# A change to a kernel

A Trainium2 kernel in raw Bass. Each change is traced through the code before it is run; then its result is given, and at the end why.

## The inputs

From the reference program:

~~~python
kernel_name = 'mk_adaln_ffn_d1_seqx_r8_489a11'
~~~

The reference program's inputs, by name, type and shape:

~~~text
x: float32 [8, 128, 256]
cond_2048: float32 [8, 256]
L0_cond_ada_w: float32 [256, 1536]
L0_cond_ada_b: float32 [1536]
L0_cond_qkv_w: float32 [256, 6144]
L0_cond_qkv_b: float32 [6144]
L0_cond_out_w: float32 [2048, 256]
L0_cond_out_b: float32 [256]
L0_cond_ffn_w1: float32 [256, 1024]
L0_cond_ffn_b1: float32 [1024]
L0_cond_ffn_w2: float32 [1024, 256]
L0_cond_ffn_b2: float32 [256]
L0_ffn_W_fc: float32 [1024, 256]
L0_ffn_W_proj: float32 [256, 1024]
~~~

## The kernel

This version passes the check below. Parts that the changes do not touch are left out, as marked.

~~~python
from contextlib import ExitStack
import concourse.bass as bass
from concourse import mybir
F32 = mybir.dt.float32
F32R = mybir.dt.float32r
BF16 = mybir.dt.bfloat16
ALU = mybir.AluOpType
ACT = mybir.ActivationFunctionType
AX = mybir.AxisListType
P = 128
B = 8
D = 256
KD = D // P
H = 16
HG = 4
NG = H // HG
SQ = 4
NQ = B // SQ
TQ = SQ * P
HID = 1024
NC = HID // P
UG = NQ * HG
NU = NG * UG
# ... lines 24 to 29 left out
SHIFT1, SCALE1, GATE1, SHIFT2, SCALE2, GATE2 = (KD * n for n in range(6))
# ... lines 31 to 36 left out
BQ, BK, BV, BS, BO, BY = 0, 1, 2, 3, 4, 6
def adaln_block(nc, x, cond, ada_w, ada_b, qkv_w, qkv_b, out_w, out_b, ffn_w1, ffn_b1, ffn_w2, ffn_b2,
                w_fc, w_proj, out):
    ctx = ExitStack()
    with ctx:
# ... lines 42 to 45 left out
        xt = sb("xt", [P, B, D])
        xr = sb("xr", [P, B, D])
        yT = sb("yT", [P, KD, B * P])
        xfull = sb("xfull", [P, KD, TQ])
        x_hi = sb("x_hi", [P, KD, B * P], F32R)
        x_lo = sb("x_lo", [P, KD, B * P], F32R)
        raw_qk = sb("raw_qk", [P, 2 * KD, HG * P])
        raw_v = sb("raw_v", [P, KD, HG * P])
        raw_o = sb("raw_o", [P, HG, D])
        raw_w2 = sb("raw_w2", [P, NC * D // 2])
# ... lines 56 to 59 left out
        wo_hi = sb("wo_hi", [P, HG, D], F32R)
        wo_lo = sb("wo_lo", [P, HG, D], F32R)
        w1_hi = sb("w1_hi", [P, KD * HID], F32R)
        w1_lo = sb("w1_lo", [P, KD * HID], F32R)
        w2_hi = sb("w2_hi", [P, NC * D], F32R)
        w2_lo = sb("w2_lo", [P, NC * D], F32R)
# ... lines 66 to 74 left out
        probT = sb("probT", [P, SQ, P])
# ... lines 76 to 82 left out
        PIECE = 2 * D
# ... lines 84 to 89 left out
        t_scale = sb("t_scale", [P, NS], BF16)
        t_thr = sb("t_thr", [P, NS])
        t_w = sb("t_w", [P, NG, 2 * PIECE], BF16)
# ... lines 93 to 97 left out
        neg_half = sb("neg_half", [P, SQ])
# ... lines 99 to 102 left out
        scratch = sb("scratch", [P, SQ])
# ... lines 104 to 109 left out
        crow, arow, brow = rows[0:B, 0:D], rows[0:NA, D:D + P], rows[0:NBIAS - NA, D + P:D + 2 * P]
        ada_w1 = hbuf[:, :, :]
        ada_w2 = xr[:, :, :].rearrange("p (k a) d -> p k (a d)", k=KD)
# ... lines 113 to 117 left out
        w1_chunks, wv_chunks, wo_chunks = (
            tuple(t.rearrange("p (c t) -> p c t", t=TQ) for t in (hi, lo)) for hi, lo in (
                (w1_hi[:, :], w1_lo[:, :]),
# ... lines 121 to 124 left out
        bank = [ctx.enter_context(nc.psum_tensor(f"bank{n}", [P, TQ], F32)) for n in range(8)]
# ... lines 126 to 130 left out
        zeroed, ident_set, half_set = sem("zeroed"), sem("ident_set"), sem("half_set")
# ... lines 132 to 135 left out
        mod_a, mod_d, xs_hi, xs_lo = sem("mod_a"), sem("mod_d"), sem("xs_hi"), sem("xs_lo")
# ... lines 137 to 139 left out
        q_mm, k_mm, s_mm, t_mm, v_mm, pv_mm, out_mm = (
            sem(n) for n in ("q_mm", "k_mm", "s_mm", "t_mm", "v_mm", "pv_mm", "out_mm"))
        q_done, k_done, exp_done, p_done, v_done, o_h, o_l = (
            sem(n) for n in ("q_done", "k_done", "exp_done", "p_done", "v_done", "o_h", "o_l"))
        max_done, nb_done, rinv_done, y_acc = (sem(n) for n in ("max_done", "nb_done", "rinv_done", "y_acc"))
        norm_done = sem("norm_done")
        t_cast, t_summed, t_scaled, t_thrd, t_cmp, t_q, t_done = (
            sem(n) for n in ("t_cast", "t_summed", "t_scaled", "t_thrd", "t_cmp", "t_q", "t_done"))
        gated, gt_mm, xr_done, xrt_mm, xrT_done = (
            sem(n) for n in ("gated", "gt_mm", "xr_done", "xrt_mm", "xrT_done"))
        f1_mm, gelu_done, h_h, h_l, f2_mm, f2_gated, x3_done = (
            sem(n) for n in ("f1_mm", "gelu_done", "h_h", "h_l", "f2_mm", "f2_gated", "x3_done"))
        wt_mm, w1T_done, w2T_done = sem("wt_mm"), sem("w1T_done"), sem("w2T_done")
        relu_done, scaled, last_done = sem("relu_done"), sem("scaled"), sem("last_done")
        z_mm, r_done, r_h, r_l, sq_done, sq_sum, sum_mm, y3_mm, fin = (
            sem(n) for n in ("z_mm", "r_done", "r_h", "r_l", "sq_done", "sq_sum", "sum_mm", "y3_mm", "fin"))
        ones_set, root_done, rms_done, eps_set = sem("ones_set"), sem("root_done"), sem("rms_done"), sem("eps_set")
        block = ctx.enter_context(nc.Block())
        qkv_v = qkv_w.rearrange("(k p) (s g n) -> g s p k n", p=P, s=3, g=NG)
        out_v = out_w.rearrange("(g a p) d -> g p a d", g=NG, a=HG)
        w2_v = ffn_w2.rearrange("(n c p) d -> n p c d", n=2, p=P)
# ... lines 161 to 167 stand in the diff
        V_FIRST = (BV, BO, BO + 1, BY)
        def v_count(G, j, n):
            return UG * G + SQ + 2 * {1: 0, 2: 1, 5: 2, 6: 3}[j] + n + 1
        def group_units(G, js, last=False):
            for j in js:
                g, jj = (G, j) if j < UG else (G + 1, j - UG)
                vs = V_AT.get(jj, ())
                if last and jj in (5, 6):
                    vs = ()
                yield g, jj, vs, not (last and jj == UG - 1)
        def cols(quad, s=None):
            return slice(quad * TQ, (quad + 1) * TQ) if s is None else slice((quad * SQ + s) * P, (quad * SQ + s + 1) * P)
        def head_output(i):
            return (o2_hi, o2_lo) if isinstance(i, int) and i == NU - 2 else (o_hi, o_lo)
# ... lines 182 to 188 left out
        def _(sp):
# ... lines 190 to 192 left out
            sp.dma_start(ada_w1, ada_w[:, 0:2 * D].rearrange("(k p) n -> p k n", p=P)).then_inc(ada1_in, 16)
# ... lines 194 to 199 left out
            sp.dma_start(ada_w2, ada_w[:, 2 * D:6 * D].rearrange("(k p) n -> p k n", p=P)).then_inc(ada2_in, 16)
# ... lines 201 to 204 left out
            with sp.Fori(0, NG - 1) as G:
# ... lines 206 to 222 left out
            sp.wait_ge(wqk_l, HG * NG)
# ... lines 224 to 226 left out
            for b in (0, 1, 2, 3, 4, 5, 7):
# ... lines 228 to 231 left out
                sp.dma_start(out[b], xr[:, b, :]).then_inc(out_done_dma, 16)
            sp.wait_ge(out_done_dma, 16 * B)
        @block.gpsimd
        def _(pool):
            nc.gpsimd.memset(ident[:, :], 0.0).then_inc(zeroed, 1)
            nc.gpsimd.memset(neg_half[:, :], -0.5).then_inc(half_set, 1)
# ... lines 238 to 251 left out
            def w1_lo_part(n):
                s = slice(n * TQ, (n + 1) * TQ)
                lo_part(w1_lo[:, s], raw_w1[:, s], w1_hi[:, s], w1_h, n + 1, w1_l)
            def w2_lo_part(n):
                s, r = slice(n * TQ, (n + 1) * TQ), slice(n % 2 * TQ, (n % 2 + 1) * TQ)
                lo_part(w2_lo[:, s], raw_w2[:, r], w2_hi[:, s], w2_h, n + 1, w2_l)
            def rstd_of(e):
# ... lines 259 to 261 left out
                if e == 0:
                    pool.wait_ge(half_set, 1)
                pool.wait_ge(ve_done, e + 1)
                nc.gpsimd.tensor_tensor(rstd[:, s], var_eps[:, s], neg_half[:, :], ALU.pow).then_inc(rstd_done, 1)
            def normalise(i, j):
                pool.wait_ge(rinv_done, i + 1)
                e = prob[:, j % 2, :, :]
                nc.gpsimd.tensor_tensor(e, e, rinv[:, j % 2, :].unsqueeze(2).broadcast_to([P, SQ, P]),
                                        ALU.mult).then_inc(norm_done, 1)
            def ternary_signs(G):
                pool.wait_ge(t_cmp, 2 * G + 2)
                nc.gpsimd.tensor_tensor(t_up[:, :], t_up[:, :], t_dn[:, :], ALU.subtract).then_inc(t_q, 1)
            def ternary_values(G):
                pool.wait_ge(t_q, G + 1)
                dst = t_w[:, G, :] if isinstance(G, int) else t_w[:, bass.ds(G, 1), :].rearrange("p g n -> p (g n)")
                nc.gpsimd.tensor_tensor(dst.rearrange("p (s c) -> p s c", c=GROUP),
                                        t_up[:, :].rearrange("p (s c) -> p s c", c=GROUP),
                                        t_scale[:, :].unsqueeze(2).broadcast_to([P, NS, GROUP]), ALU.mult).then_inc(t_done, 1)
            def unit(G, j, last=False):
                normalise(UG * G + j, j)
                if j == 0:
                    wqk_lo_part(3, HG * G + 4)
                if j == 1:
                    wo_lo_part(0, 2 * G + 1)
# ... lines 286 to 298 stand in the diff
                        wv_lo_part(k, KD * G + KD + k + 1)
                if j == 5:
                    wqk_lo_part(0, HG * G + HG + 1)
                    wqk_lo_part(1, HG * G + HG + 2)
                if j == 6:
                    wqk_lo_part(2, HG * G + HG + 3)
            rstd_of(0)
            rstd_of(1)
            wqk_lo_part(0, 1)
            for k in range(KD):
                wv_lo_part(k, k + 1)
            for a in range(1, 3):
                wqk_lo_part(a, a + 1)
            for j in range(2):
                unit(0, j)
            with pool.Fori(0, NG - 1) as G:
                for g, j, _, _ in group_units(G, range(2, UG + 2)):
                    unit(g, j)
                    if j == 0:
                        ternary_signs(G)
                    if j == 1:
# ... lines 320 to 327 stand in the diff
            nc.gpsimd.tensor_tensor(xr[:, B - 1, :], h2[:, 1, 0:D], xt[:, B - 1, :], ALU.add).then_inc(last_done, 1)
        @block.scalar
        def _(act):
            def hi_part(hi, raw, hi_sem):
                nc.scalar.activation(hi, raw, ACT.Copy).then_inc(hi_sem, 1)
            def wkeep_v(k, loaded):
                act.wait_ge(wv_in, loaded)
                hi_part(wv_hi[:, k, :], raw_v[:, k, :], wv_h)
            def wqk_hi_part(a, loaded):
                act.wait_ge(wqk_in, loaded)
# ... lines 338 to 341 left out
            def modulate(e, shift, scale, src):
                quad = e % NQ
                act.wait_ge(xt_done, e + 1)
                act.wait_ge(ada_ready, 1 if e < NQ else 2)
                if e >= 1:
                    act.wait_ge(xs_lo, KD * e)
                for s in range(SQ):
                    b = quad * SQ + s
                    m = nc.scalar.activation(xfull[:, 0, s * P:(s + 1) * P], src[0][:, s * P:(s + 1) * P], ACT.Identity,
                                             bias=ada[:, shift, b:b + 1], scale=ada[:, scale, b:b + 1])
                m.then_inc(mod_a, 1)
                act.wait_ge(mod_a, e + 1)
                hi_part(x_hi[:, 0, cols(quad)], xfull[:, 0, :], xs_hi)
                act.wait_ge(mod_d, e + 1)
                hi_part(x_hi[:, 1, cols(quad)], xfull[:, 1, :], xs_hi)
# ... lines 357 to 360 left out
            def keep_v(b, count, src=BV):
                act.wait_ge(v_mm, count)
                nc.scalar.activation(vals[:, b, :], bank[src][:, :], ACT.Copy).then_inc(v_done, 1)
            def keep_q(G, j):
                biased_hi(qT[:, :], bank[BQ][:, :], HG * G + QB + j % HG, q_mm, UG * G + j + 1, q_done)
            def o_hi_part(G, j):
                biased_hi(head_output(UG * G + j)[0][:, :], bank[BO][:, :], HG * G + VB + j % HG, pv_mm, UG * G + j + 1, o_h)
            def before(G, j):
                return (G, j - 1) if j else (G - 1, UG - 1)
            def copy_xrT(quad, src):
                act.wait_ge(xrt_mm, quad + 1)
                for c in range(KD):
                    m = nc.scalar.activation(yT[:, c, cols(quad)], src[c][:, :], ACT.Copy)
                m.then_inc(xrT_done, 1)
# ... lines 375 to 382 stand in the diff
                                             bias=nbias[:, j % 2, s:s + 1], scale=SCALE,
                                             accum_out=rowsum[:, j % 2, s:s + 1])
                e.then_inc(exp_done, 1)
                if more:
                    G1, j1 = (G, j + 1) if j < UG - 1 else (G + 1, 0)
                    keep_q(G1, j1)
                if j == 0:
                    wqk_hi_part(3, 32 * G + 32)
                if j == 1:
                    wo_hi_part(0, 16 * G + 16)
                if j == 2:
                    wo_hi_part(1, 16 * G + 16)
                if not last:
                    if j == 2:
                        act.wait_ge(tern_in, 32 * G + 32)
                        nc.scalar.activation(t_bf[:, :], t_raw[:, :, :].rearrange("p a b -> p (a b)"), ACT.Copy).then_inc(t_cast, 1)
# ... lines 399 to 406 left out
                else:
                    if j == 2:
                        act.wait_ge(tern_in, 32 * NG)
                        nc.scalar.activation(t_bf[:, :], t_raw[:, :, :].rearrange("p a b -> p (a b)"), ACT.Copy).then_inc(t_cast, 1)
                    if j in W2_AT and j != UG - 1:
                        w2_hi_part(W2_AT[j])
                    for n in W1_AT.get(j, ()):
                        act.wait_ge(w1_in, 16)
                        s = slice(n * TQ, (n + 1) * TQ)
# ... lines 416 to 425 stand in the diff
                    keep_v(vs[1], v_count(G, j, 1), BQ)
            act.wait_ge(small_t, 1)
            nc.scalar.activation(condT[:, :, :], bank[7][:, 0:KD * B].rearrange("p (k b) -> p k b", k=KD), ACT.Copy).then_inc(small_cp, 1)
            act.wait_ge(small_t, 2)
            nc.scalar.activation(bias[:, 0:NA], bank[6][:, 0:NA], ACT.Copy).then_inc(small_cp, 1)
            wqk_hi_part(0, 32)
            modulate(0, SHIFT1, SCALE1, bank[0:2])
            for k in range(KD):
                wkeep_v(k, 16)
            act.wait_ge(small_t, 3)
            nc.scalar.activation(bias[:, NA:NBIAS], bank[4][:, 0:NBIAS - NA], ACT.Copy).then_inc(small_cp, 1)
# ... lines 437 to 439 left out
            modulate(1, SHIFT1, SCALE1, bank[6:8])
            keep_v(0, 1)
            wqk_hi_part(2, 32)
            unit(0, 0, (), True)
            for b in range(1, SQ):
                keep_v(b, b + 1, V_FIRST[b])
            unit(0, 1, V_AT[1], True)
            with act.Fori(0, NG - 1) as G:
                for g, j, vs, more in group_units(G, range(2, UG + 2)):
                    unit(g, j, vs, more)
# ... lines 450 to 455 stand in the diff
                n = NC * quad + c
                act.wait_ge(f1_mm, n + 1)
                if n >= 2:
                    act.wait_ge(h_l, n - 1)
                nc.scalar.activation(hbuf[:, n % 2, :], bank[n % 2][:, :], ACT.Gelu,
                                     bias=bias[:, F1B + c:F1B + c + 1]).then_inc(gelu_done, 1)
                act.wait_ge(gelu_done, n + 1)
                hi_part(hid_hi[:, c, :], hbuf[:, n % 2, :], h_h)
            def x3_hi(quad):
                for k in range(KD):
                    act.wait_ge(x3_done, KD * quad + k + 1)
# ... lines 467 to 472 stand in the diff
            nc.scalar.activation(ones[:, :], neg_half[:, 0:2], ACT.Copy, scale=-2.0).then_inc(ones_set, 1)
            for c in range(NC):
                ffn1_gelu(1, c)
                if c == 3:
                    x3_hi(0)
            act.wait_ge(half_set, 1)
            nc.scalar.activation(scratch[:, :], neg_half[:, :], ACT.Sqrt, scale=-2.0)
            def relu_of(quad, c):
                n = NC * quad + c
# ... lines 482 to 485 left out
            def square_root(quad):
# ... lines 487 to 489 left out
                nc.scalar.activation(root[:, q], bank[(BY, 0)[quad]][:, 0:2 * SQ].rearrange("p (s x) -> p s x", x=2)[:, :, 0],
                                     ACT.Sqrt, scale=1.0 / HID, bias=rms_eps[:, :]).then_inc(root_done, 1)
# ... lines 492 to 497 left out
            def ternary_hidden(quad, c, between=None):
# ... lines 499 to 501 left out
                if between:
                    between()
# ... lines 504 to 511 left out
            for c in range(NC):
                if c + 1 < NC:
                    relu_of(0, c + 1)
                ternary_hidden(0, c, between=(lambda: x3_hi(1)) if c == NC - 1 else None)
# ... lines 516 to 527 left out
            nc.scalar.activation(h2[:, 1, 0:D], bank[Y3[B - 1]][:, 0:D], ACT.Copy, scale=rms[:, B - 1:B]).then_inc(scaled, 1)
            act.wait_ge(fin, B - 1)
            act.dma_start(out[B - 2], xr[:, B - 2, :]).then_inc(out_done_dma, 16)
        @block.vector
        def _(dve):
# ... lines 533 to 544 left out
            def normalise(e, src):
                quad = e % NQ
                dve.wait_ge(mv_done, e + 1)
                dve.wait_ge(rstd_done, e + 1)
                if e:
                    dve.wait_ge(xt_done, e)
                if e == NQ:
                    dve.wait_ge(w1_l, 4)
                xn_e = xn if e < NQ else xn2
                for s in range(SQ):
                    n = e * SQ + s
                    m = nc.vector.tensor_scalar(xn_e[:, s, :], src[:, quad * SQ + s, :], mv[:, n, 0:1], rstd[:, n:n + 1],
                                                ALU.subtract, ALU.mult)
                m.then_inc(xn_done, 1)
            def modulate(e, shift, scale, src, between=None):
                quad = e % NQ
                dve.wait_ge(xt_done, e + 1)
                dve.wait_ge(ada_ready, 1 if e < NQ else 2)
                if e:
                    dve.wait_ge(xs_lo, KD * e)
                for s in range(SQ):
                    b = quad * SQ + s
                    m = nc.vector.tensor_scalar(xfull[:, 1, s * P:(s + 1) * P], src[1][:, s * P:(s + 1) * P],
                                                ada[:, scale + 1, b:b + 1], ada[:, shift + 1, b:b + 1], ALU.mult, ALU.add)
                m.then_inc(mod_d, 1)
                if between:
                    between()
                dve.wait_ge(mod_d, e + 1)
                split_lo(quad, KD * e)
            def split_lo(quad, count):
                for k in range(KD):
                    dve.wait_ge(xs_hi, count + k + 1)
                    nc.vector.tensor_tensor(x_lo[:, k, cols(quad)], xfull[:, k, :], x_hi[:, k, cols(quad)].bitcast(F32),
                                            ALU.subtract).then_inc(xs_lo, 1)
# ... lines 579 to 581 left out
            def keep_p(i):
                dve.wait_ge(t_mm, i + 1)
                nc.vector.tensor_copy(probT[:, :, :].rearrange("p s t -> p (s t)"), bank[BV][:, :]).then_inc(p_done, 1)
# ... lines 585 to 587 left out
            def o_lo_part(G, j):
                hi, lo = head_output(UG * G + j)
                dve.wait_ge(o_h, UG * G + j + 1)
                nc.vector.scalar_tensor_tensor(out=lo[:, :], in0=bank[BO][:, :], scalar=bias[:, bass.ds(HG * G + VB + j % HG, 1)],
                                               in1=hi[:, :].bitcast(F32), op0=ALU.add, op1=ALU.subtract).then_inc(o_l, 1)
            def before(G, j, n):
                return (G, j - n) if j >= n else (G - 1, UG + j - n)
            def accumulate(i, G, quad, last=False):
                dve.wait_ge(out_mm, i + 1)
                dve.wait_ge(y_acc, NQ * G + quad + 1)
                for c in range(KD):
                    y = yT[:, c, cols(quad)]
                    if last:
                        m = nc.vector.scalar_tensor_tensor(out=y, in0=bank[BY + c][:, :], scalar=bias[:, OB + c:OB + c + 1], in1=y,
                                                           op0=ALU.add, op1=ALU.add)
                    else:
                        m = nc.vector.tensor_tensor(y, bank[BY + c][:, :], y, ALU.add)
                m.then_inc(y_acc, 1)
                if last:
                    dve.wait_ge(y_acc, NQ * G + quad + 2)
                    for c in range(KD):
                        y = yT[:, c, cols(quad)].rearrange("p (s t) -> p s t", s=SQ)
                        m = nc.vector.tensor_tensor(y, y, seq_scale(GATE1 + c, quad), ALU.mult)
# ... lines 611 to 617 stand in the diff
                dve.wait_ge(t_summed, G + 1)
                nc.vector.tensor_scalar(t_scale[:, :], t_sum[:, :], 1.0 / GROUP, CLIP, ALU.mult, ALU.max).then_inc(t_scaled, 1)
                dve.wait_ge(t_scaled, G + 1)
                nc.vector.tensor_scalar(t_thr[:, :], t_scale[:, :], HALF_UP, None, ALU.mult).then_inc(t_thrd, 1)
            def ternary_compare(G, sign):
                dve.wait_ge(t_thrd, G + 1)
                w = t_bf[:, :].rearrange("p (s c) -> p s c", c=GROUP)
                dst = (t_up if sign > 0 else t_dn)[:, :].rearrange("p (s c) -> p s c", c=GROUP)
                nc.vector.scalar_tensor_tensor(out=dst, in0=w, scalar=float(sign), in1=t_thr[:, :].unsqueeze(2).broadcast_to([P, NS, GROUP]),
                                               op0=ALU.mult, op1=ALU.is_gt).then_inc(t_cmp, 1)
            def add_residual(quad):
# ... lines 629 to 656 stand in the diff
                    accumulate(i - 2, G - 1, 1)
# ... lines 658 to 669 stand in the diff
            dve.wait_ge(x_in[1], 16)
            stats_of(1, xt)
            def ada_part(n, c0, c1, s0, src):
                dve.wait_ge(small_cp, 2)
                dve.wait_ge(ada_mm, 1 + SQ * n)
                nc.vector.tensor_tensor(ada[:, c0:c1, :], src[:, c0 * B:c1 * B].rearrange("p (c b) -> p c b", b=B),
                                        bias[:, c0:c1].unsqueeze(2).broadcast_to([P, c1 - c0, B]), ALU.add).then_inc(ada_sum, 1)
                dve.wait_ge(ada_sum, n + 1)
                nc.vector.tensor_scalar(ada[:, s0:s0 + KD, :], ada[:, s0:s0 + KD, :], 1.0, None, ALU.add).then_inc(ada_ready, 1)
            ada_part(0, 0, GATE1, SCALE1, bank[5])
            modulate(0, SHIFT1, SCALE1, bank[0:2])
            normalise(1, xt)
            dve.wait_ge(small_cp, 3)
            keep_k(0, 0)
            modulate(1, SHIFT1, SCALE1, bank[6:8])
            unit(0, 0, (), True)
            ada_part(1, GATE1, NA, SCALE2, bank[7])
            unit(0, 1, V_AT[1], True)
            with dve.Fori(0, NG - 1) as G:
                for g, j, vs, more in group_units(G, range(2, UG + 2)):
                    unit(g, j, vs, more)
# ... lines 691 to 699 stand in the diff
            def x3_steps(quad):
                def gate(c):
                    def step():
                        if c == 0:
                            dve.wait_ge(f2_mm, quad + 1)
                            dve.wait_ge(xs_lo, KD * (4 + quad))
                        nc.vector.scalar_tensor_tensor(
                            out=xfull[:, c, :].rearrange("p (s t) -> p s t", s=SQ), in0=bank[BY + c][:, :].rearrange("p (s t) -> p s t", s=SQ),
                            scalar=bias[:, F2B + c:F2B + c + 1], in1=seq_scale(GATE2 + c, quad),
                            op0=ALU.add, op1=ALU.mult).then_inc(f2_gated, 1)
                    return step
                def residual(c):
                    def step():
                        dve.wait_ge(f2_gated, KD * quad + c + 1)
                        dve.wait_ge(xrT_done, quad + 1)
                        nc.vector.tensor_tensor(xfull[:, c, :], xfull[:, c, :], yT[:, c, cols(quad)], ALU.add).then_inc(x3_done, 1)
                    return step
                return gate(0), gate(1), residual(0), residual(1)
            def copy_wT(n):
                dve.wait_ge(wt_mm, n + 1)
                nc.vector.tensor_copy((w1T, w2T)[n // 2][:, n % 2 * HID:(n % 2 + 1) * HID],
# ... lines 721 to 731 stand in the diff
            copy_wT(0)
            copy_wT(1)
            modulate(3, SHIFT2, SCALE2, bank[BO:BO + 2])
            copy_wT(2)
            copy_wT(3)
            gate0, gate1, residual0, residual1 = x3_steps(0)
            for c in range(NC):
                h_lo_part(1, c)
                if c == 0:
                    gate0()
# ... lines 742 to 768 left out
            def finish(b):
                dve.wait_ge(y3_mm, b + 1)
                dve.wait_ge(rms_done, b // SQ + 1)
                nc.vector.scalar_tensor_tensor(out=xr[:, b, :], in0=bank[Y3[b]][:, 0:D], scalar=rms[:, b:b + 1],
# ... lines 773 to 812 left out
            for b in (4, 5, 6):
                finish(b)
        @block.tensor
        def _(pe):
            def split_mm(dst, terms, start=True, stop=True):
                for n, (ah, al, bh, bl) in enumerate(terms):
                    nc.tensor.matmul(dst, ah, bh, start=start and n == 0, stop=False)
                    nc.tensor.matmul(dst, ah, bl, start=False, stop=False)
                    m = nc.tensor.matmul(dst, al, bh, start=False, stop=stop and n == len(terms) - 1)
                return m
# ... lines 823 to 832 stand in the diff
                split_mm(bank[dst][:, :], [(x_hi[:, k, b * P:(b + 1) * P], x_lo[:, k, b * P:(b + 1) * P],
                                           wv_hi[:, k, :], wv_lo[:, k, :]) for k in range(KD)]).then_inc(v_mm, 1)
            def scores(i, first):
                pe.wait_ge(q_done, i + 1)
                pe.wait_ge(k_done, i + 1)
                if not first:
                    pe.wait_ge(exp_done, i)
                for s in range(SQ):
                    t = slice(s * P, (s + 1) * P)
                    m = nc.tensor.matmul(bank[BS][:, t], qT[:, t], kT[:, t], start=True, stop=True)
                m.then_inc(s_mm, 1)
            def transpose_p(i, j, blocks=None):
                pe.wait_ge(norm_done, i + 1)
                if blocks is not None:
                    pe.wait_ge(v_done, blocks)
                for s in range(SQ):
                    m = nc.tensor.transpose(bank[BV][:, s * P:(s + 1) * P], prob[:, j % 2, s, :], ident[:, :])
                m.then_inc(t_mm, 1)
            def pv(G, j):
                a, quad = j % HG, j // HG
                pe.wait_ge(p_done, UG * G + j + 1)
                if isinstance(G, int) and UG * G + j == NU - 2:
                    pe.wait_ge(o_l, NU - 2)
                pe.wait_ge(v_done, UG * G + SQ * (quad + 1))
                for s in range(SQ):
                    b, h = quad * SQ + s, slice(a * P, (a + 1) * P)
                    m = nc.tensor.matmul(bank[BO][:, s * P:(s + 1) * P], vals[:, b, h], probT[:, s, :], start=True, stop=True)
                m.then_inc(pv_mm, 1)
# ... lines 861 to 870 left out
                m.then_inc(out_mm, 1)
            def before(G, j, n):
                return (G, j - n) if j >= n else (G - 1, UG + j - n)
            def unit(G, j, vs, more, extra=None):
                i = UG * G + j
                known = isinstance(i, int)
                blocks = UG * G + SQ + {2: 2, 3: 4, 6: 6, 7: 8}[j] if j in ((2, 3) if known and G == NG - 1 else (2, 3, 6, 7)) else None
                scores(i, known and i == 0)
                if not known or i >= 1:
                    transpose_p(i - 1, (j - 1) % 2, None if blocks is None else blocks - 1)
# ... lines 881 to 897 stand in the diff
                    out_product(*before(G, j, 2))
                if vs:
                    pe.wait_ge(p_done, i)
                    v_block(VG, vs[0])
                if extra:
                    pe.wait_ge(xr_done, 1)
                if not known or i >= 1:
                    pv(*before(G, j, 1))
                if vs:
                    pe.wait_ge(q_done, i + 2)
# ... lines 908 to 915 left out
            def ada_product(c0, c1, w, dst):
                at = 0 if w is ada_w1 else GATE1
# ... lines 918 to 922 left out
            def transpose_x(e, dst):
                pe.wait_ge(xn_done, e + 1)
                src = xn if e < NQ else xn2
                for k in range(KD):
                    for s in range(SQ):
                        m = nc.tensor.transpose(dst[k][:, s * P:(s + 1) * P], src[:, s, k * P:(k + 1) * P], ident[:, :])
                m.then_inc(xt_done, 1)
# ... lines 930 to 935 left out
            for _ in range(12):
                nc.tensor.transpose(bank[BS][:, 0:P], ident[:, :], ident[:, :])
            pe.wait_ge(xs_lo, KD)
            qk_products(0, 0)
# ... lines 940 to 943 left out
            qk_products(0, 1)
# ... lines 945 to 947 left out
            pe.wait_ge(xs_lo, 2 * KD)
# ... lines 949 to 952 left out
                ada_product(GATE1 + 2 * b, GATE1 + 2 * b + 2, ada_w2, bank[7])
            ada_product(GATE1, GATE1 + 2, ada_w2, bank[7])
            pe.wait_ge(v_done, 1)
            unit(0, 1, V_AT[1], True)
            pe.wait_ge(ada_ready, 2)
            with pe.Fori(0, NG - 1) as G:
                for g, j, vs, more in group_units(G, range(2, UG + 2)):
                    unit(g, j, vs, more)
            def transpose_y(quad):
# ... lines 962 to 968 stand in the diff
                pe.wait_ge(xr_done, quad + 1)
                for c in range(KD):
                    for s in range(SQ):
                        m = nc.tensor.transpose(dst[c][:, s * P:(s + 1) * P], xr[:, quad * SQ + s, c * P:(c + 1) * P], ident[:, :])
                m.then_inc(xrt_mm, 1)
            def transpose_y0():
                pe.wait_ge(o_l, NU - 3)
                transpose_y(0)
# ... lines 977 to 983 stand in the diff
                    pe.wait_ge(gelu_done, n - 1)
                split_mm(bank[n % 2][:, :],
                         [(w1_hi[:, k * HID + c * P:k * HID + (c + 1) * P], w1_lo[:, k * HID + c * P:k * HID + (c + 1) * P],
                           x_hi[:, k, cols(quad)], x_lo[:, k, cols(quad)]) for k in range(KD)]).then_inc(f1_mm, 1)
            def ffn2_chunk(quad, n, c):
                if c == 0:
                    pe.wait_ge(h_l, NC * quad + n + 1)
                w = slice(n * D + c * P, n * D + (c + 1) * P)
                m = split_mm(bank[BY + c][:, :], [(w2_hi[:, w], w2_lo[:, w], hid_hi[:, n, :], hid_lo[:, n, :])],
# ... lines 993 to 1001 left out
                dst = bank[2 + k][:, :].bitcast(BF16)
                for c in range(NC):
                    m = nc.tensor.transpose(dst[:, c * P:(c + 1) * P], fc[:, c // 2, c % 2, k * P:(k + 1) * P], ident_bf[:, :])
                m.then_inc(wt_mm, 1)
            def transpose_proj(half):
                dst = bank[4 + half][:, :].bitcast(BF16)
                for c in range(NC // 2):
                    n = half * (NC // 2) + c
                    for mm in range(KD):
# ... lines 1011 to 1023 stand in the diff
                    pe.wait_ge(ident_set, 2)
                    transpose_fc(0)
                    transpose_fc(1)
            pe.wait_ge(w2_l, 4)
            pe.wait_ge(y_acc, NQ * NG + 1)
            ffn2(0, 0)
            pe.wait_ge(xr_done, 2)
            transpose_x(3, bank[BO:BO + 2])
            pe.wait_ge(w1T_done, KD)
# ... lines 1033 to 1040 left out
            pe.wait_ge(xs_lo, 4 * KD)
            for c in range(NC):
                ffn1(1, c)
            def ternary1(quad, c):
# ... lines 1045 to 1047 left out
                for k in range(KD):
                    w = w1T[:, k * HID + c * P:k * HID + (c + 1) * P]
                    for part in (x_hi, x_lo):
                        m = nc.tensor.matmul(bank[n % 2][:, :], w, part[:, k, cols(quad)],
                                             start=k == 0 and part is x_hi, stop=k == KD - 1 and part is x_lo)
                m.then_inc(z_mm, 1)
            def ternary2(quad, c, seqs):
                pe.wait_ge(r_l, NC * quad + c + 1)
                for s in seqs:
                    if quad and c == 0 and s in (1, 2):
                        pe.wait_ge(fin, s)
                    for n, part in enumerate(hidden(quad, c)):
                        m = nc.tensor.matmul(bank[Y3[quad * SQ + s]][:, 0:D], part[:, s * P:(s + 1) * P], w2T[:, c * D:(c + 1) * D],
# ... lines 1061 to 1072 left out
            pe.wait_ge(xs_lo, 5 * KD)
# ... lines 1074 to 1083 left out
            pe.wait_ge(xrT_done, 2)
            for c in range(NC):
                ternary2(0, c, range(SQ))
            pe.wait_ge(xs_lo, 6 * KD)
            pe.wait_ge(ones_set, 1)
            LAG = 3
            for c in range(NC):
# ... lines 1091 to 1097 left out
                for n in {5: (0, 1), 6: (2,), 7: (3,)}.get(c, ()):
# ... lines 1099 to 1125 left out
~~~

## The check

Each version is built for the chip and then run in the instruction-level simulator with its race detector on. The run must end, and the outputs must be finite and agree with the reference within bounds. A version can fail by a data race, a semaphore race, a deadlock, NaN or inf, wrong values, a read of memory that it has not written, or a refusal by the build. The simulator fills memory that was never written with NaN and refuses most reads of bytes that still belong to an earlier tile.

## Change 1, to the kernel above

~~~diff
--- before.py
+++ after.py
@@ -161,7 +161,7 @@
         fc_v = w_fc.rearrange("(g n p) d -> g p n d", g=NG, p=P)
         proj_v = w_proj.rearrange("(m p) (g c) -> g p m c", p=P, g=NG)
         V_AT = {1: (4, 5), 2: (6, 7), 5: (0, 1), 6: (2, 3)}
-        W1_AT = {4: (0, 1), 5: (2,), 6: (3,)}
+        W1_AT = {3: (0, 1), 4: (2, 3)}
         W2_AT = {2: 0, 3: 1, 6: 2, 7: 3}
         ON_SCALAR = (3, 5)
         Y3 = (2, 3, 4, 5, 7, 2, 3, 6)
@@ -286,13 +286,15 @@
                 if j == 2:
                     wo_lo_part(1, 2 * G + 2)
                 if last:
-                    if j in (4, 5, 6):
-                        for n in W1_AT[j]:
-                            w1_lo_part(n)
-                    if j == UG - 2:
+                    for n in W1_AT.get(j, ()):
+                        w1_lo_part(n)
+                    if j == 5:
+                        ternary_signs(G)
+                    if j == 6:
+                        ternary_values(G)
                         rstd_of(2)
-                    if j in W2_AT:
-                        w2_lo_part(W2_AT[j])
+                    for n in {2: (0,), 3: (1,), 7: (2, 3)}.get(j, ()):
+                        w2_lo_part(n)
                     return
                 if j == 3:
                     for k in range(KD):
@@ -320,8 +322,6 @@
                         ternary_values(G)
             for j in range(2, UG):
                 unit(NG - 1, j, last=True)
-            ternary_signs(NG - 1)
-            ternary_values(NG - 1)
             rstd_of(3)
             nc.gpsimd.memset(rms_eps[:, :], RMS_EPS).then_inc(eps_set, 1)
             pool.wait_ge(scaled, 1)
@@ -375,8 +375,13 @@
             def w2_hi_part(n):
                 act.wait_ge(w2_in, 16 * (n // 2 + 1))
                 hi_part(w2_hi[:, n * TQ:(n + 1) * TQ], raw_w2[:, n % 2 * TQ:(n % 2 + 1) * TQ], w2_h)
+            def keep_p(i):
+                act.wait_ge(t_mm, i + 1)
+                nc.scalar.activation(probT[:, :, :].rearrange("p s t -> p (s t)"), bank[BV][:, :], ACT.Copy).then_inc(p_done, 1)
             def unit(G, j, vs, more, last=False):
                 i = UG * G + j
+                if last and j >= UG - 2:
+                    keep_p(i - 1)
                 act.wait_ge(nb_done, i + 1)
                 for s in range(SQ):
                     e = nc.scalar.activation(prob[:, j % 2, s, :], bank[BS][:, s * P:(s + 1) * P], ACT.Exp,
@@ -416,10 +421,6 @@
                         hi_part(w1_hi[:, s], raw_w1[:, s], w1_h)
                 if vs:
                     keep_v(vs[0], v_count(G, j, 0))
-                if last and j == UG - 1:
-                    copy_xrT(0, bank[0:2])
-                    act.wait_ge(half_set, 1)
-                    nc.scalar.activation(scratch[:, :], neg_half[:, :], ACT.Gelu)
                 if not (isinstance(i, int) and i == 0):
                     o_hi_part(*before(G, j))
                 if vs:
@@ -450,6 +451,9 @@
             for g, j, vs, more in group_units(NG - 1, range(2, UG), last=True):
                 unit(g, j, vs, more, last=True)
             modulate(2, SHIFT2, SCALE2, bank[0:2])
+            keep_p(NU - 1)
+            act.wait_ge(half_set, 1)
+            nc.scalar.activation(scratch[:, :], neg_half[:, :], ACT.Gelu)
             o_hi_part(NG - 1, UG - 1)
             w2_hi_part(3)
             def ffn1_gelu(quad, c):
@@ -467,6 +471,8 @@
                     hi_part(x_hi[:, k, cols(quad)], xfull[:, k, :], xs_hi)
             for c in range(NC):
                 ffn1_gelu(0, c)
+                if c == 1:
+                    copy_xrT(0, (bank[BO + 1], bank[BS]))
             modulate(3, SHIFT2, SCALE2, bank[BO:BO + 2])
             copy_xrT(1, bank[2:4])
             act.wait_ge(half_set, 1)
@@ -611,7 +617,9 @@
                     m.then_inc(gated, 1)
             def seq_scale(chunk, quad):
                 return ada[:, chunk, quad * SQ:(quad + 1) * SQ].unsqueeze(2).broadcast_to([P, SQ, P])
-            def ternary_scale(G):
+            def ternary_scale(G, free=False):
+                if free:
+                    dve.wait_ge(t_done, G)
                 dve.wait_ge(t_cast, G + 1)
                 w = t_bf[:, :].rearrange("p (s c) -> p s c", c=GROUP)
                 nc.vector.tensor_reduce(t_sum[:, :], w, axis=AX.X, op=ALU.add, apply_absolute_value=True).then_inc(t_summed, 1)
@@ -629,28 +637,33 @@
                 dve.wait_ge(gt_mm, quad + 1)
                 for n in range(2):
                     s = slice(quad * SQ + 2 * n, quad * SQ + 2 * n + 2)
-                    m = nc.vector.tensor_tensor(xr[:, s, :].rearrange("p s d -> p (s d)"), bank[BO + n][:, :],
+                    m = nc.vector.tensor_tensor(xr[:, s, :].rearrange("p s d -> p (s d)"), bank[BO + 1 - n][:, :],
                                                 xt[:, s, :].rearrange("p s d -> p (s d)"), ALU.add)
                 m.then_inc(xr_done, 1)
             def unit(G, j, vs, more, last=False):
                 i = UG * G + j
                 first = isinstance(i, int) and i == 0
+                end = last and j >= UG - 2
+                if end:
+                    o_lo_part(*before(G, j, 2))
                 dve.wait_ge(s_mm, i + 1)
                 nc.vector.tensor_reduce(negmax[:, j % 2, :], bank[BS][:, :].rearrange("p (s t) -> p s t", s=SQ),
                                         axis=AX.X, op=ALU.max, negate=True).then_inc(max_done, 1)
                 dve.wait_ge(max_done, i + 1)
                 nc.vector.tensor_scalar(nbias[:, j % 2, :], negmax[:, j % 2, :], SCALE, None, ALU.mult).then_inc(nb_done, 1)
-                if not isinstance(i, int) or i >= 2:
+                if (not isinstance(i, int) or i >= 2) and not end:
                     o_lo_part(*before(G, j, 2))
-                if not first:
+                if not first and not end:
                     keep_p(i - 1)
+                if last and j == UG - 2:
+                    add_residual(0)
+                if last and j == UG - 1:
+                    normalise(2, xr)
                 dve.wait_ge(exp_done, i + 1)
                 nc.vector.reciprocal(rinv[:, j % 2, :], rowsum[:, j % 2, :]).then_inc(rinv_done, 1)
                 if more:
                     G1, j1 = (G, j + 1) if j < UG - 1 else (G + 1, 0)
                     keep_k(G1, j1)
-                    if last and j == UG - 2:
-                        add_residual(0)
                 if j == 5:
                     accumulate(i - 2, G, 0, last)
                 if j == 1 and not (isinstance(G, int) and G == 0):
@@ -658,12 +671,10 @@
                 if last and j == UG - 2:
                     dve.wait_ge(xr_done, 1)
                     stats_of(2, xr)
-                if last and j == UG - 1:
-                    normalise(2, xr)
-                if j == 3:
-                    ternary_scale(G)
-                if j in (4, 7) and not (last and j == UG - 1):
-                    ternary_compare(G, 1 if j == 4 else -1)
+                if j == (2 if last else 3):
+                    ternary_scale(G, free=last)
+                if j in ((3, 4) if last else (4, 7)):
+                    ternary_compare(G, -1 if j == (4 if last else 7) else 1)
             dve.wait_ge(x_in[0], 16)
             stats_of(0, xt)
             normalise(0, xt)
@@ -691,9 +702,8 @@
             for g, j, vs, more in group_units(NG - 1, range(2, UG), last=True):
                 unit(g, j, vs, more, last=True)
             o_lo_part(NG - 1, UG - 2)
-            modulate(2, SHIFT2, SCALE2, bank[0:2], lambda: keep_p(NU - 1))
+            modulate(2, SHIFT2, SCALE2, bank[0:2])
             o_lo_part(NG - 1, UG - 1)
-            ternary_compare(NG - 1, -1)
             def h_lo_part(quad, c):
                 n = NC * quad + c
                 plain_lo(hid_lo[:, c, :], hbuf[:, n % 2, :], hid_hi[:, c, :], h_h, n + 1, h_l)
@@ -721,11 +731,11 @@
                                       bank[2 + n][:, :].bitcast(BF16)).then_inc((w1T_done, w2T_done)[n // 2], 1)
             for c in range(NC):
                 h_lo_part(0, c)
-                if c == 0:
+                if c == 1:
                     accumulate(NU - 1, NG - 1, 1, last=True)
-                if c == 3:
+                if c == 4:
                     add_residual(1)
-                if c == 4:
+                if c == 5:
                     dve.wait_ge(xr_done, 2)
                     stats_of(3, xr)
             normalise(3, xr)
@@ -823,10 +833,12 @@
             def project(dst, qk, a, quad):
                 return split_mm(dst[:, :], [(wqk_hi[:, qk * KD + k, a * P:(a + 1) * P], wqk_lo[:, qk * KD + k, a * P:(a + 1) * P],
                                              x_hi[:, k, cols(quad)], x_lo[:, k, cols(quad)]) for k in range(KD)])
-            def qk_products(G, j):
+            def qk_products(G, j, between=None):
                 a, quad = j % HG, j // HG
                 pe.wait_ge(wqk_l, HG * G + a + 1)
                 project(bank[BQ], 0, a, quad).then_inc(q_mm, 1)
+                if between:
+                    between()
                 project(bank[BK], 1, a, quad).then_inc(k_mm, 1)
             def v_block(G, b, dst=BV):
                 pe.wait_ge(wv_l, KD * G + KD)
@@ -881,17 +893,14 @@
                 if more:
                     if blocks is not None:
                         pe.wait_ge(v_done, blocks)
-                    qk_products(*((G, j + 1) if j < UG - 1 else (G + 1, 0)))
-                if extra:
-                    extra()
+                    qk_products(*((G, j + 1) if j < UG - 1 else (G + 1, 0)), between=extra)
                 if known and i == NU - 1:
-                    transpose_xr(0, bank[0:2])
                     out_product(*before(G, j, 2))
                     pv(*before(G, j, 1))
-                    pe.wait_ge(p_done, i)
+                    transpose_x(2, bank[0:2])
+                    pe.wait_ge(exp_done, NU)
+                    transpose_xr(0, (bank[BO + 1], bank[BS]))
                     transpose_p(i, j % 2)
-                    pe.wait_ge(xrT_done, 1)
-                    transpose_x(2, bank[0:2])
                     return
                 VG = G + 1 if j in (5, 6) else G
                 if not known or i >= 2:
@@ -962,7 +971,7 @@
                 pe.wait_ge(gated, quad + 1)
                 for s in range(SQ):
                     for c in range(KD):
-                        m = nc.tensor.transpose(bank[BO + s // 2][:, (s % 2) * D + c * P:(s % 2) * D + (c + 1) * P],
+                        m = nc.tensor.transpose(bank[BO + 1 - s // 2][:, (s % 2) * D + c * P:(s % 2) * D + (c + 1) * P],
                                                 yT[:, c, cols(quad, s)], ident[:, :])
                 m.then_inc(gt_mm, 1)
             def transpose_xr(quad, dst):
@@ -977,7 +986,6 @@
             for g, j, vs, more in group_units(NG - 1, range(2, UG), last=True):
                 unit(g, j, vs, more, extra=transpose_y0 if j == UG - 2 else None)
             out_product(NG - 1, UG - 2)
-            pv(NG - 1, UG - 1)
             def ffn1(quad, c):
                 n = NC * quad + c
                 if n >= 2:
@@ -1011,13 +1019,28 @@
                         m = nc.tensor.transpose(dst[:, c * D + mm * P:c * D + (mm + 1) * P],
                                                 proj[:, n // 2, mm, (n % 2) * P:(n % 2 + 1) * P], ident_bf[:, :])
                 m.then_inc(wt_mm, 1)
-            pe.wait_ge(xs_lo, 3 * KD)
+            def first_ffn1():
+                for k in range(KD):
+                    pe.wait_ge(xs_hi, 2 * KD + k + 1)
+                    for part in (w1_hi, w1_lo):
+                        nc.tensor.matmul(bank[0][:, :], part[:, k * HID:k * HID + P], x_hi[:, k, cols(0)],
+                                         start=k == 0 and part is w1_hi, stop=False)
+                for k in range(KD):
+                    pe.wait_ge(xs_lo, 2 * KD + k + 1)
+                    m = nc.tensor.matmul(bank[0][:, :], w1_hi[:, k * HID:k * HID + P], x_lo[:, k, cols(0)],
+                                         start=False, stop=k == KD - 1)
+                m.then_inc(f1_mm, 1)
             pe.wait_ge(w1_l, 4)
             for c in range(NC):
-                ffn1(0, c)
-                if c == 1:
+                if c:
+                    ffn1(0, c)
+                else:
+                    first_ffn1()
+                    pv(NG - 1, UG - 1)
+                if c == 2:
                     out_product(NG - 1, UG - 1)
-                if c == 4:
+                if c == 5:
+                    pe.wait_ge(xrT_done, 1)
                     transpose_y(1)
                 if c == 6:
                     pe.wait_ge(t_done, NG)
~~~

### Trace

1. The hunks, in order (NU=32, UG=8; the last group is G=3, units i=26..31).
 - W1_AT moves the w1 splits to j=3 and j=4.
 - Pool: `w1_lo_part` follows W1_AT. Signs move to j=5, values to j=6, and w2_lo(2) and (3) to j=7. The trailing ternary calls go.
 - ACT: a new `keep_p` at j=6, 7 and after `modulate(2)` (probT, bank 2, p_done). `copy_xrT(0)` moves to c==1 and reads banks 5 and 3. The Gelu preload moves.
 - DVE: `ternary_scale` gets `t_done`; residual banks swap to 5, 4; units 30 and 31 are reordered; scale and compares run at j=2, 3, 4; the ffn steps shift by one.
 - PE: `between` in `qk_products`; a new unit 31 tail; `transpose_y` swaps banks; `first_ffn1` is added; pv(31) and out_product(31) move; a new `xrT_done` wait appears.

2. w1. ACT at i=27 writes w1_hi chunks 0 and 1 and at i=28 chunks 2 and 3, each after `act.wait_ge(w1_in, 16)`. Pool's parts at the same j wait w1_h 1..4 in that order. Could w1_in depend on something later than ACT unit 27? SP passes `wqk_l, HG * NG` =16, which pool reaches at unit (3,0). The lines around the w1 load are left out, so nothing printed makes the load later. No cycle is visible.

3. Ternary for G=3. DVE unit 26 waits t_done 3, which pool gives after unit (3,1), without needing DVE unit 26. That covers t_scale, and also t_up and t_dn at j=3. t_cast 4 comes from ACT unit 26 after exp and keep_q(27); these need nb_done 27 and PE's products, all earlier than the DVE wait. Compare signs: j=3 gives +1, since `-1 if j == 4 else 1`, and j=4 gives −1. In earlier groups j=4 gives +1 and j=7 gives −1, as before. t_cmp reaches 6+2=8, and `pool.wait_ge(t_cmp, 2 * G + 2)` is 8. Pool's values at j=6 wait t_q 4. The count is consistent.

4. p_done now has two incrementers. Can the wait for 30 be met by the wrong one? DVE's last is keep_p(28), value 29. ACT's keep_p(29) waits t_mm 30. That transpose follows pv(28) on PE, which waited p_done 29, so the increments are ordered. The Trainium skill's page on TensorE states that matmuls start and complete in program order, so t_mm 30 also covers pv(28)'s read of probT. The same holds for keep_p(30) and keep_p(31).

5. Which orderings did the removed DVE keep_p supply? It ordered reciprocal(i) after normalise(i-2) read rinv[j%2]. At i=30, `s_mm` 31 comes from scores(30), issued after transpose_p(28), which waited norm_done 29. At i=31 transpose_p(29) plays that part. The prob slot is covered by the same chain through nb_done. Nothing is left open.

6. Unit 30 for a deadlock. PE: scores(30), transpose_p(29), BQ product, transpose_y0, BK product, out_product(28), xr_done 1, pv(29).
 - transpose_y0 waits o_l 29. DVE gives it at the start of unit 30, through o_h 29 from ACT unit 29.
 - gated 1 comes from accumulate(27) at DVE unit 29.
 - DVE add_residual(0) waits gt_mm 1 after s_mm 31 only, before exp_done 31; keep_k(31) follows, and its k_mm comes after the transposes.
 - pv(29) waits p_done 30, from ACT's first act in unit 30, which needs only t_mm 30.
 No step waits on a later one. Bank 4 held pv(28), read by o_lo(28) under o_l 29. pv(29) overwrites it after xr_done 1.

7. The swapped banks: transposes of s=0,1 go to `BO + 1 - s // 2` = 5 and of s=2,3 to 4. The residual reads n=0 from 5 and n=1 from 4. The two formulas match for both quads.

8. Unit 31. DVE: o_lo(29) waits o_h 30 (ACT unit 30 after pv(29)), then max, nbias, normalise(2). The last waits rstd_done 3 from pool j=6, which needs mv_done 3 from DVE stats_of(2) at the end of unit 30. w1_l 4 is from pool unit 28. PE: out_product(29) has o_l 30; pv(30) has p_done 31 from ACT keep_p(30) and o_l 30. transpose_x(2) waits xn_done 3 and writes banks 0 and 1, whose readers ended before scores(31) passed q_done and k_done 32. Then exp_done 32 releases bank 3, and DVE's max read of it precedes nb_done. Bank 5 was released by xr_done 1. transpose_p(31) writes bank 2 after p_done 31. norm_done 32 needs rinv 32, which DVE reaches after exp_done 32; exp(31) needs nothing from the PE tail. This closes.

9. After the loop. PE out_product(30) needs o_l 31: DVE's first step there, fed by o_hi(30). `first_ffn1` writes bank 0 after xs_hi 5. ACT raised that after `act.wait_ge(mod_a, e + 1)`, so its read of bank 0 is over. The terms are w1_hi·x_hi, w1_lo·x_hi, w1_hi·x_lo for k=0,1, with start once and stop on the last: the same six products as split_mm in another order. f1_mm becomes 1.
 Is `pv(31)` behind `first_ffn1` a cycle? It waits p_done 32: ACT keep_p(31) after modulate(2), needing t_mm 32, already issued. xs_lo 6 needs DVE modulate(2), which precedes o_lo(31). o_hi(31) waits pv_mm 32, with nothing before pv(31) needing it. No cycle. Bank 4 is free by o_l 31 in out_product(30).
 ffn1(0,1) writes bank 1; xs_hi 6 followed mod_d 3, DVE's read of it.

10. ffn trips. c=2: ffn1 waits gelu_done 1, then out_product(31) waits o_l 32. DVE accumulate(31) after h_lo(0,1) waits out_mm 32. ACT gelu(2) needs h_l 1, and gelu(3) h_l 2: both were given before the accumulate. c=5: gelu_done 4 is reachable, since gelu(3) needs f1_mm 4 and h_l 2. `pe.wait_ge(xrT_done, 1)` then holds transpose_y(1) until ACT has read bank 5; bank 4 is covered by o_l 32. DVE's add_residual(1) after h_lo(0,4) waits gt_mm 2, and h_h 5 needs only f1_mm 5 and h_l 3. Finally c=7 runs after the release.
 c=6: transpose_fc writes banks 2 and 3. Bank 2's reader is covered by p_done 32 in pv(31), bank 3's copy_xrT by the same xrT_done wait.

11. yT quad 0 is overwritten by copy_xrT(0) after xrt_mm 1. PE read it in transpose_y0 earlier on the same queue, and DVE's writes precede gated 1. Pool's w2_lo(3) waits w2_h 4 from ACT after o_hi(31); normalise(31) is ahead of it in pool, so t_mm 32 is not blocked. PE asks w2_l 4 only after the ffn1 loop. rstd_of(3) waits mv_done 4, from DVE c==5.

12. Legality: keep_p on ACT is a Copy from PSUM to fp32 SBUF, which the skill's PSUM page permits at element alignment. No DMA or GpSimd operand is in PSUM. No new buffers are allocated.

13. Weighing: no fault was followed to a failure. The riskiest new access is transpose_xr(0) into banks 5 and 3, closed before it by `pe.wait_ge(exp_done, NU)` and after it by `pe.wait_ge(xrT_done, 1)`. What remains uncertain is the aliasing of xn2 and raw_w1 and the SP waits, which are left out. The forecast is a pass.

Verdict before the run: it passes the check (chance of passing: 88 in 100).

### Result

The version passed the check. It also gave the right result on a Trainium2 chip.

## Why change 1 passed

A near version failed with a data race:

~~~text
RaceCondition: Single-core race (core 0)
WRITE(t_scale) without proper synchronization with prior op READ(t_scale) which is Pool instruction #75, but this WRITE is only synchronized with Pool instructions through #73.
Prior Instruction I-265 :  PL TensorTensor out=[dt.bfloat16@t_w_set:R[Pool_tmp_270][[4096, 128], [1, 1024]]] in=[dt.bfloat16@t_up_set:[[1024, 128], [1, 1024]], dt.bfloat16@t_scale_set:[[16, 128], [1, 16], [0, 64]]] op=AluOpType.mult  update:S[t_done]++1
[cut]
~~~

From that version to this one:

~~~diff
--- before.py
+++ after.py
@@ -618,5 +618,7 @@
             def seq_scale(chunk, quad):
                 return ada[:, chunk, quad * SQ:(quad + 1) * SQ].unsqueeze(2).broadcast_to([P, SQ, P])
-            def ternary_scale(G):
+            def ternary_scale(G, free=False):
+                if free:
+                    dve.wait_ge(t_done, G)
                 dve.wait_ge(t_cast, G + 1)
                 w = t_bf[:, :].rearrange("p (s c) -> p s c", c=GROUP)
@@ -671,5 +673,5 @@
                     stats_of(2, xr)
                 if j == (2 if last else 3):
-                    ternary_scale(G)
+                    ternary_scale(G, free=last)
                 if j in ((3, 4) if last else (4, 7)):
                     ternary_compare(G, -1 if j == (4 if last else 7) else 1)
~~~

The deciding rule comes from the message: a write must be synchronized with the earlier read of the same bytes. The last group's scale now runs at j=2 and overwrites `t_scale`. Pool reads it for G=2 in `ternary_values`, issued after `unit(g, j)` with g=3, j=1.

The near version called `ternary_scale(G)` without the wait. Its message names this pair: a write of `t_scale` against Pool #75, a mult reading `t_scale` with `update:S[t_done]++1`, ordered only through #73. That fits the code: in DVE unit 26, `keep_p(25)` waits t_mm 26, which rests on norm_done 26. That is `normalise(25)`, issued before the values; #73 is likely it.

At the old place, j=3, `keep_p(26)` rests on norm_done 27, from `normalise(26)`, issued after the values on Pool. That protected it there. Here `dve.wait_ge(t_done, G)` with G=3 is met only after three value passes, G=0, 1 and 2, so the read of `t_scale` has completed before the overwrite. The same wait precedes the overwrite of `t_up` at j=3. Pool can give t_done 3 without DVE unit 26, so the wait does not hang.

The trace in hindsight. The forecast was right. Step 3 decided it: t_done 3 comes from Pool after unit (3,1) and precedes the `t_scale` write. Step 13 ranked `transpose_xr(0)` as riskiest, while the access that broke nearby was `t_scale`.

Step 6 is false in "after s_mm 31 only": DVE unit 30 waits o_h 29 before that and `max_done` 31 after it, ahead of `add_residual(0)`. Neither adds a cycle. Step 3 is false in placing `t_dn` at j=3: in the last group j=3 writes `t_up` and j=4 writes `t_dn`, both after the wait. Step 1 is false in moving w2_lo(3) to j=7: `W2_AT` already had it there, and only w2_lo(2) moves.

Steps 8, 9 and 10 give o_l waits of 30, 31 and 32 to `out_product`, whose body is left out. Step 2 rested on left-out SP lines. The pass settles the open doubts on xn2, raw_w1 and the SP waits for the simulator run; the chip run gave the right result.

To carry over. When a producer step moves one unit earlier in a software pipeline, recompute which consumer instruction the remaining wait chain reaches at the new place, and check that it reaches the last read of each buffer overwritten.
